# A change to a kernel

A Trainium2 kernel in Tile for eight cores. Each change is traced through the code before it is run; then its result is given, and at the end why.

## The inputs

From the reference program:

~~~python
kernel_name = 'mk_xattn_seq_d1_seqx_r2_9f31bb'
~~~

The reference program's inputs, by name, type and shape, before any split over the cores:

~~~text
x: bfloat16 [16, 512, 512]
ctx_1024: bfloat16 [16, 512, 512]
L0_xattn_wq: bfloat16 [512, 512]
L0_xattn_wk: bfloat16 [512, 512]
L0_xattn_wv: bfloat16 [512, 512]
L0_xattn_bq: bfloat16 [512]
L0_xattn_bk: bfloat16 [512]
L0_xattn_bv: bfloat16 [512]
L0_xattn_wo: bfloat16 [512, 512]
L0_xattn_bo: bfloat16 [512]
L0_xattn_ln1_g: bfloat16 [512]
L0_xattn_ln1_b: bfloat16 [512]
L0_xattn_ln2_g: bfloat16 [512]
L0_xattn_ln2_b: bfloat16 [512]
L0_xattn_w1: bfloat16 [512, 2048]
L0_xattn_b1: bfloat16 [2048]
L0_xattn_w2: bfloat16 [2048, 512]
L0_xattn_b2: bfloat16 [512]
~~~

## The kernel

This version passes the check below.

~~~python
from collections import deque
from contextlib import ExitStack
import ml_dtypes
import numpy as np
import concourse.bass as bass
import concourse.tile as tile
from concourse import mybir
from concourse.libnrt import PhysicalAddress, get_dma_mask_from_physical
from concourse.replica_groups import logical_to_physical_core_id
BF = mybir.dt.bfloat16
F32 = mybir.dt.float32
ACT = mybir.ActivationFunctionType
ALU = mybir.AluOpType
W = "L0_xattn_"
B, S, D, H, HD, FF = 2, 512, 512, 16, 32, 2048
NEG = -1e30
EPS = 1e-5
SCALE = 1.0 / 32.0 ** 0.5
SHIFT = 416.0
SUM_LO, SUM_HI = 1e-33, 1e36
def input_shard_spec():
    s = (("core_a", "core_b", "hbm"), None, None)
    return {"x": s, "ctx_1024": s}
def _tables():
    p = np.arange(128)
    t = np.zeros((128, 5 * 128 + 512), np.float32)
    t[:, 0:128] = np.eye(128)
    for r in range(4):
        for c in (128, 256):
            t[32 * r, c:c + 128] = -1.0
            t[32 * r + 27, c:c + 128] = SHIFT
        t[:, 384 + 32 * r + 27] = 1.0
        for i in range(26):
            d = p - 5 * i
            t[32 * r + 1 + i, 128:256] = np.where(d < 0, 0.0, 2.0 ** (25.0 * np.clip(d, 0, 5)))
            v = np.where((d >= 0) & (d < 5), -(2.0 ** (-25.0 * np.clip(d, 0, 4) - 10)), 0.0)
            t[:, 384 + 32 * r + 1 + i] = v
            t[32 * r + 1 + i, 512:640] = v
    t[:, 640:1152] = np.where(np.arange(512)[None, :] <= p[:, None] + 384, 0.0, NEG)
    return t.astype(ml_dtypes.bfloat16)
def _send_all(tc, every, mine, store):
    n = len(mine)
    with tc.collective(replica_groups=[list(range(8))], shared_outs=[e[:] for e in every], sems=n) as cc:
        for arm in tc.SwitchCoreId([mybir.EngineType.Pool, mybir.EngineType.SP], n=128):
            rank = arm.logical % 8
            base = arm.logical - rank
            dst = logical_to_physical_core_id(base, arm.node_id_4)
            pa = PhysicalAddress.from_phys(dst, node_id=arm.node_id_4)
            if rank == 0:
                cc.wait_entry_barrier(synchronizes=[e[:] for e in every])
                cnt = 0
                for r in range(1, 8):
                    src = logical_to_physical_core_id(base + r, arm.node_id_4)
                    cnt += get_dma_mask_from_physical(src, dst).bit_count()
                for i in range(n):
                    cc.wait_inc(cc.sems[i], cnt, acquire=[every[i][:]])
                    store(i)
            else:
                mask = get_dma_mask_from_physical(int(arm) % 128, dst)
                for i in range(n):
                    cc.remote_dma(every[i][:, rank - 1, :], mine[i][:], remote_sem=cc.sems[i],
                                  pid=pa.pnc, routing_id=pa.rid, dma_engine_mask=mask)
def kernel(tc, ins, outs):
    nc = tc.nc
    out = outs[0]
    x_in, c_in = ins["x"], ins["ctx_1024"]
    w = lambda n: ins[W + n]
    P = 128
    PE, ACTE, DVE = mybir.EngineType.PE, mybir.EngineType.Activation, mybir.EngineType.DVE
    with ExitStack() as st:
        def pool(name, bufs=1, **kw):
            return st.enter_context(tc.tile_pool(name=name, bufs=bufs, **kw))
        const = pool("const")
        work = pool("work", 2)
        ps_att = pool("ps_att", 1, space=bass.MemoryType.PSUM)
        ps_mm = pool("ps_mm", 2, space=bass.MemoryType.PSUM)
        ps_pv = pool("ps_pv", 1, space=bass.MemoryType.PSUM)
        ps_tr = pool("ps_tr", 1, space=bass.MemoryType.PSUM)
        mine = [const.tile([P, D], BF, name=f"mine{i}") for i in range(8)]
        x2 = [[const.tile([P, D], F32, name=f"x2_{b}_{t}") for t in range(4)] for b in range(B)]
        wo_t = const.tile([P, 4, D], BF, name="wo")
        w1_t = const.tile([P, 4, FF], BF, name="w1")
        w2_t = const.tile([P, 16, D], BF, name="w2")
        attn_st = st.enter_context(ExitStack())
        ap_ = attn_st.enter_context(tc.tile_pool(name="attn", bufs=1))
        raw_st = attn_st.enter_context(ExitStack())
        raw = raw_st.enter_context(tc.tile_pool(name="raw", bufs=1, side="right"))
        tok = lambda ap, b: ap[b].rearrange("(t p) d -> p t d", p=P)
        kxn = lambda ap: ap.rearrange("(k p) n -> p k n", p=P)
        ctx_t = [raw.tile([P, 4, D], BF, name=f"ctx{b}") for b in range(B)]
        x_t = [raw.tile([P, 4, D], BF, name=f"xin{b}") for b in range(B)]
        wk_t, wq_t, wv_t = (raw.tile([P, 4, D], BF, name=n) for n in ("wk", "wq", "wv"))
        consts = const.tile([P, 5 * P + 512], BF, name="consts")
        vecs = const.tile([40, P], BF, name="vecs")
        bob = const.tile([P, D], BF, name="bob")
        b2b = const.tile([P, D], BF, name="b2b")
        tab = nc.inline_tensor(_tables(), name="attn_tables")
        nc.scalar.dma_start(out=consts[:, 0:P], in_=tab[:, 0:P])
        for h in range(2):
            nc.sync.dma_start(out=x_t[0][:, 2 * h:2 * h + 2, :], in_=tok(x_in, 0)[:, 2 * h:2 * h + 2, :])
        for h in range(2):
            nc.scalar.dma_start(out=ctx_t[0][:, 2 * h:2 * h + 2, :], in_=tok(c_in, 0)[:, 2 * h:2 * h + 2, :])
        for h in range(2):
            cols = slice(256 * h, 256 * h + 256)
            nc.sync.dma_start(out=wk_t[:, :, cols], in_=kxn(w("wk"))[:, :, cols])
            nc.sync.dma_start(out=wq_t[:, :, cols], in_=kxn(w("wq"))[:, :, cols])
        row = 0
        for n, r in (("bq", 4), ("bv", 4), ("ln1_g", 4), ("ln1_b", 4), ("ln2_g", 4), ("ln2_b", 4), ("b1", 16)):
            nc.scalar.dma_start(out=vecs[row:row + r, :], in_=w(n).rearrange("(r p) -> r p", p=P))
            row += r
        nc.sync.dma_start(out=consts[:, P:], in_=tab[:, P:])
        nc.sync.dma_start(out=wv_t[:], in_=kxn(w("wv")))
        nc.sync.dma_start(out=ctx_t[1][:], in_=tok(c_in, 1))
        nc.sync.dma_start(out=x_t[1][:], in_=tok(x_in, 1))
        nc.sync.dma_start(out=wo_t[:], in_=kxn(w("wo")))
        nc.sync.dma_start(out=bob[:], in_=w("bo")[:].partition_broadcast(P))
        nc.sync.dma_start(out=b2b[:], in_=w("b2")[:].partition_broadcast(P))
        nc.sync.dma_start(out=w1_t[:], in_=kxn(w("w1")))
        nc.sync.dma_start(out=w2_t[:], in_=kxn(w("w2")))
        ident, umask, negsel, vcols, vT = (consts[:, i * P:(i + 1) * P] for i in range(5))
        cmask = consts[:, 5 * P:5 * P + 512]
        mhalf = const.tile([P, 1], F32, name="mhalf")
        nc.gpsimd.memset(mhalf[:], -0.5)
        negc = const.tile([P, 1], F32, name="negc")
        nc.gpsimd.memset(negc[:], -SHIFT * SCALE)
        ones = const.tile([P, 1], BF, name="ones")
        nc.gpsimd.memset(ones[:], 1.0)
        vt = [ap_.tile([P, 4, H, HD + 1], BF, name=f"v{b}") for b in range(B)]
        for b in range(B):
            nc.gpsimd.memset(vt[b][:, :, :, HD:HD + 1], 1.0)
        mx = [const.tile([P, P], BF, name=f"mx{i}") for i in range(2)]
        fb = attn_st.enter_context(tc.tile_pool(name="exact", bufs=1))
        mxs = fb.tile([P, 4, P], BF, name="mxs")
        vec = const.tile([P, 40], F32, name="vec")
        V_BQ, V_BV, V_G1, V_B1, V_G2, V_B2, V_FF = 0, 4, 8, 12, 16, 20, 24
        vcol = lambda base, i: vec[:, base + i:base + i + 1]
        recs = [const.tile([P, 8, 8], F32, name=f"recs{b}") for b in range(B)]
        kTs = [ap_.tile([P, 4, S], BF, name=f"kT{b}") for b in range(B)]
        qTs = [ap_.tile([P, 4, S], BF, name=f"qT{b}") for b in range(B)]
        oTs = [const.tile([P, 4, S], BF, name=f"oT{b}") for b in range(B)]
        kT, qT, oT = ([[t[:, g, :] for g in range(4)] for t in ts] for ts in (kTs, qTs, oTs))
        def ln_tile(src, dst, eng):
            s6 = work.tile([P, 6], F32, name="s6", bufs=4)
            mv = work.tile([P, 2], F32, name="mv", bufs=4)
            nc.vector.bn_stats(out=s6[:], in_=src)
            nc.vector.bn_aggr(out=mv[:], in_=s6[:])
            rstd = work.tile([P, 1], F32, name="rstd", bufs=4)
            nc.vector.tensor_scalar(out=rstd[:], in0=mv[:, 1:2], scalar1=EPS, scalar2=None, op0=ALU.add)
            nc.gpsimd.tensor_tensor(out=rstd[:], in0=rstd[:], in1=mhalf[:], op=ALU.pow)
            if eng is nc.vector:
                eng.tensor_scalar(out=dst, in0=src, scalar1=mv[:, 0:1], scalar2=rstd[:], op0=ALU.subtract, op1=ALU.mult)
                return
            nmr = work.tile([P, 1], F32, name="nmr", bufs=4)
            nc.vector.scalar_tensor_tensor(out=nmr[:], in0=mv[:, 0:1], scalar=-1.0, in1=rstd[:],
                                           op0=ALU.mult, op1=ALU.mult)
            affine(eng, dst, src, rstd[:], nmr[:])
        def transpose4(srcs, ps_pool, tag):
            ps = ps_pool.tile([P, 1024], BF, name=tag)
            for t, s in enumerate(srcs):
                nc.tensor.transpose(ps[:, t * P:(t + 1) * P], s, ident)
            return ps[:, 0:len(srcs) * P]
        def affine(eng, dst, src, scale, bias):
            if eng is nc.scalar:
                nc.scalar.activation(out=dst, in_=src, func=ACT.Identity, scale=scale, bias=bias)
            else:
                eng.tensor_scalar(out=dst, in0=src, scalar1=scale, scalar2=bias, op0=ALU.mult, op1=ALU.add)
        def copy(eng, dst, src):
            if eng is nc.scalar:
                nc.scalar.copy(out=dst, in_=src)
            else:
                eng.tensor_copy(out=dst, in_=src)
        ctxT = [[raw.tile([P, S], BF, name=f"ctxT{c}", bufs=2) for c in range(4)] for b in range(B)]
        xT = [[raw.tile([P, S], BF, name=f"xT{c}", bufs=2) for c in range(4)] for b in range(B)]
        xn = [[raw.tile([P, D], BF, name=f"xn{t}", bufs=1) for t in range(4)] for b in range(B)]
        spare = [(ps_tr, "tr"), (ps_mm, "mm"), (ps_pv, "pv"), (ps_mm, "mm")]
        def tr_ctx(b, c, where, eng):
            ps = transpose4([ctx_t[b][:, t, c * P:(c + 1) * P] for t in range(4)], *where)
            copy(eng, ctxT[b][c][:], ps)
        def ln_x(b, eng):
            for t in range(4):
                ln_tile(x_t[b][:, t, :], xn[b][t][:], eng)
            for t in range(4):
                nc.gpsimd.tensor_tensor(out=x2[b][t][:], in0=x_t[b][:, t, :], in1=bob[:], op=ALU.add)
        def tr_x(b, c, where, eng):
            ps = transpose4([xn[b][t][:, c * P:(c + 1) * P] for t in range(4)], *where)
            affine(eng, xT[b][c][:], ps, vcol(V_G1, c), vcol(V_B1, c))
        def gemm(lhs, rhs, n=4):
            ps = ps_mm.tile([P, 512], F32, name="mm")
            for k in range(n):
                nc.tensor.matmul(ps[:], lhsT=lhs(k), rhs=rhs(k), start=k == 0, stop=k == n - 1)
            return ps
        def proj_k(b, g):
            ps = gemm(lambda k: wk_t[:, k, g * P:(g + 1) * P], lambda k: ctxT[b][k][:])
            jk = work.tile([P, P], BF, name="jk")
            km = work.tile([P, 1], F32, name="km")
            nc.vector.tensor_scalar(out=jk[:], in0=ps[:, 0:P], scalar1=-1.0 / P, scalar2=0.0, op0=ALU.mult, op1=ALU.add,
                                    accum_out=km[:])
            nc.vector.tensor_scalar(out=kT[b][g], in0=ps[:], scalar1=km[:], scalar2=None, op0=ALU.add)
        def proj_q(b, g, eng=nc.vector):
            ps = gemm(lambda k: wq_t[:, k, g * P:(g + 1) * P], lambda k: xT[b][k][:])
            if eng is nc.scalar:
                eng.activation(out=qT[b][g], in_=ps[:], func=ACT.Identity, bias=vcol(V_BQ, g), scale=1.0)
            else:
                eng.tensor_scalar(out=qT[b][g], in0=ps[:], scalar1=vcol(V_BQ, g), scalar2=None, op0=ALU.add)
        def proj_v(b, t):
            ps = gemm(lambda k: ctxT[b][k][:, t * P:(t + 1) * P], lambda k: wv_t[:, k, :])
            nc.vector.tensor_copy(out=vt[b][:, t, :, 0:HD], in_=ps[:].rearrange("p (h e) -> p h e", h=H))
        rows = [slice(32 * r, 32 * r + 32) for r in range(4)]
        N_OF = [512, 384, 256, 128]
        def scores(ps, off, k, q, kt):
            for r in range(4):
                nc.tensor.matmul(ps[:, r, off:off + N_OF[kt]], lhsT=k[rows[r], kt * P:(kt + 1) * P],
                                 rhs=q[rows[r], kt * P:S], start=True, stop=False)
        def first_scores(ps, off, b, g):
            for r in range(4):
                nc.tensor.matmul(ps[:, r, off:off + P], lhsT=qT[b][g][rows[r], 0:P], rhs=kT[b][g][rows[r], 0:P],
                                 start=True, stop=False)
            for r in range(4):
                nc.tensor.matmul(ps[:, r, off:off + P], lhsT=vT[rows[r], :], rhs=umask[rows[r], :],
                                 start=False, stop=True)
            nc.vector.tensor_reduce(out=mx[g % 2][:].rearrange("p (r c) -> p r c", r=4)[:, :, 0:1],
                                    in_=ps[:, :, off:off + P], axis=mybir.AxisListType.X, op=ALU.max)
        def wall(ps, off, rhs, stop=True):
            for r in range(4):
                nc.tensor.matmul(ps[:, r, off:off + P], lhsT=umask[rows[r], :], rhs=rhs[rows[r], :],
                                 start=False, stop=stop)
        def expo(ps, n, name):
            pt = ap_.tile([P, 4, n], BF, name=name, bufs=2)
            nc.scalar.activation(out=pt[:], in_=ps[:, :, 0:n], func=ACT.Exp, scale=SCALE, bias=negc[:])
            return pt
        quads = [(b, g) for b in range(B) for g in range(4)]
        kq = lambda G: (kT[quads[G][0]][quads[G][1]], qT[quads[G][0]][quads[G][1]])
        pts = [[None] * 3 for _ in quads]
        mTs = [None] * 8
        osb = [None] * 8
        def max_T(G):
            ps = transpose4([mx[G % 2][:]], ps_tr, "tr")
            mTs[G] = work.tile([P, P], BF, name="mT")
            nc.vector.tensor_copy(out=mTs[G][:], in_=ps)
        def sec_first(G):
            ps = ps_att.tile([P, 4, 512], F32, name="att")
            first_scores(ps, 0, *quads[G])
        def sec_a(G):
            ps = ps_att.tile([P, 4, 512], F32, name="att")
            scores(ps, 0, *kq(G), 0)
            wall(ps, 0, mTs[G])
            pts[G][0] = expo(ps, 512, "ptA")
        def sec_b(G):
            ps = ps_att.tile([P, 4, 512], F32, name="att")
            scores(ps, 0, *kq(G), 1)
            wall(ps, 0, vT)
            if G + 1 < 8:
                first_scores(ps, 384, *quads[G + 1])
            pts[G][1] = expo(ps, 384, "ptB")
        def sec_c(G):
            ps = ps_att.tile([P, 4, 512], F32, name="att")
            scores(ps, 0, *kq(G), 2)
            wall(ps, 0, vT)
            scores(ps, 256, *kq(G), 3)
            wall(ps, 256, vT)
            pts[G][2] = expo(ps, 384, "ptC")
        def pt_block(p, r, qt, kt):
            if kt < 2:
                return p[kt][:, r, (qt - kt) * P:(qt - kt + 1) * P]
            return p[2][:, r, (qt - 2) * P:(qt - 1) * P] if kt == 2 else p[2][:, r, 256:384]
        def pv(v, p, ob, half, rec):
            ps = ps_pv.tile([P, 2, 4, HD + 1], F32, name="pv")
            for q2 in range(2):
                qt = 2 * half + q2
                for r in range(4):
                    for kt in range(qt + 1):
                        nc.tensor.matmul(ps[:, q2, r, :], lhsT=pt_block(p, r, qt, kt), rhs=v(kt, r),
                                         start=kt == 0, stop=kt == qt)
            pv_ = ps[:].rearrange("p a b e -> p (a b) e")
            nc.vector.reciprocal(out=rec, in_=pv_[:, :, HD])
            nc.vector.tensor_tensor(out=ob[:, 2 * half:2 * half + 2, :].rearrange("p a (h e) -> p (a h) e", h=4),
                                    in0=pv_[:, :, 0:HD], in1=rec.unsqueeze(2).to_broadcast([P, 8, HD]), op=ALU.mult)
        def do_pv(G, half):
            b, g = quads[G]
            if half == 0:
                osb[G] = ap_.tile([P, 4, P], BF, name="osb", bufs=2)
            pv(lambda kt, r: vt[b][:, kt, 4 * g + r, :], pts[G], osb[G], half, recs[b][:, 2 * g + half, :])
        def out_T(dst, bias, ob):
            ps = transpose4([ob[:, t, :] for t in range(4)], ps_tr, "tr")
            nc.vector.tensor_scalar(out=dst, in0=ps, scalar1=bias, scalar2=None, op0=ALU.add)
        def do_out_T(G):
            b, g = quads[G]
            out_T(oT[b][g], vcol(V_BV, g), osb[G])
        def exact_quad(b, g):
            kx = fb.tile([P, S], BF, name="kx")
            qx = fb.tile([P, S], BF, name="qx")
            vx = fb.tile([P, 4, 4, HD + 1], BF, name="vx")
            bx = fb.tile([P, 1], F32, name="bx")
            ox = fb.tile([P, S], BF, name="ox")
            nc.vector.tensor_copy(out=kx[:], in_=kTs[b][:, bass.ds(g, 1), :].rearrange("p a s -> p (a s)"))
            nc.vector.tensor_copy(out=qx[:], in_=qTs[b][:, bass.ds(g, 1), :].rearrange("p a s -> p (a s)"))
            nc.vector.tensor_copy(out=vx[:], in_=vt[b][:, :, bass.ds(4 * g, 4), :])
            nc.vector.tensor_copy(out=bx[:], in_=vec[:, bass.ds(V_BV + g, 1)])
            for qt in range(4):
                n = (qt + 1) * P
                ps = ps_att.tile([P, 4, 512], F32, name="att")
                for r in range(4):
                    nc.tensor.matmul(ps[:, r, 0:n], lhsT=qx[rows[r], qt * P:(qt + 1) * P],
                                     rhs=kx[rows[r], 0:n], start=True, stop=True)
                for r in range(4):
                    jl = fb.tile([P, 512], BF, name="jl")
                    nc.vector.tensor_tensor_reduce(
                        out=jl[:, 0:n], in0=ps[:, r, 0:n], in1=cmask[:, 384 - qt * P:384 - qt * P + n],
                        scale=1.0, scalar=-3e38, op0=ALU.add, op1=ALU.max, accum_out=mxs[:, qt, 32 * r:32 * r + 1])
            mT = fb.tile([P, S], BF, name="mTs")
            nc.vector.tensor_copy(out=mT[:], in_=transpose4([mxs[:, t, :] for t in range(4)], ps_tr, "tr"))
            p = []
            for kts in ((0,), (1,), (2, 3)):
                ps = ps_att.tile([P, 4, 512], F32, name="att")
                off = 0
                for kt in kts:
                    scores(ps, off, kx, qx, kt)
                    wall(ps, off, mT[:, kt * P:(kt + 1) * P], stop=kt == 3)
                    if kt < 3:
                        for r in range(4):
                            nc.tensor.matmul(ps[:, r, off + P:off + N_OF[kt]], lhsT=negsel[rows[r], :],
                                             rhs=mT[rows[r], (kt + 1) * P:S], start=False, stop=True)
                    off += N_OF[kt]
                pt = fb.tile([P, 4, off], BF, name=f"px{kts[0]}")
                nc.scalar.activation(out=pt[:], in_=ps[:, :, 0:off], func=ACT.Exp, scale=SCALE, bias=negc[:])
                p.append(pt)
            ob = fb.tile([P, 4, P], BF, name="obx")
            for half in range(2):
                rec = fb.tile([P, 8], F32, name="recx")
                pv(lambda kt, r: vx[:, kt, r, :], p, ob, half, rec[:])
            out_T(ox[:], bx[:], ob)
            nc.vector.tensor_copy(out=oTs[b][:, bass.ds(g, 1), :].rearrange("p a s -> p (a s)"), in_=ox[:])
        def flag(b):
            r = recs[b][:].rearrange("p a b -> p (a b)")
            t1 = work.tile([P, 64], F32, name="t1", bufs=1)
            t2 = work.tile([P, 64], F32, name="t2", bufs=1)
            bad = work.tile([P, 1], BF, name="bad", bufs=1)
            nc.vector.tensor_scalar(out=t1[:], in0=r, scalar1=1.0 / SUM_HI, scalar2=None, op0=ALU.is_lt)
            nc.vector.scalar_tensor_tensor(out=t2[:], in0=r, scalar=1.0 / SUM_LO, in1=t1[:], op0=ALU.is_gt, op1=ALU.add,
                                           accum_out=bad[:])
            ps = ps_tr.tile([P, 512], F32, name="tr")
            nc.tensor.matmul(ps[0:1, 0:1], lhsT=bad[:], rhs=ones[:], start=True, stop=True)
            fl = work.tile([1, 1], mybir.dt.int32, name="fl")
            nc.vector.tensor_copy(fl[:], ps[0:1, 0:1])
            return fl
        def fallback(b, fl):
            v = nc.values_load(fl[0:1, 0:1], min_val=0, max_val=128 * 64)
            with tc.If(v != 0, preferred_fallthrough_block=False, name=f"exact{b}"):
                with tc.For_i(0, 4, 1) as g:
                    exact_quad(b, g)
        hT = [[const.tile([P, S], BF, name=f"hT{c}", bufs=1) for c in range(4)] for b in range(B)]
        hn = [None, None]
        def out_proj(b, t):
            if t == 0:
                hn[b] = [work.tile([P, D], BF, name="h", bufs=4) for _ in range(4)]
            ps = gemm(lambda g: oTs[b][:, g, t * P:(t + 1) * P], lambda g: wo_t[:, g, :])
            nc.vector.tensor_tensor(out=x2[b][t][:], in0=ps[:], in1=x2[b][t][:], op=ALU.add)
            ln_tile(x2[b][t][:], hn[b][t][:], nc.scalar if b and t < 3 else nc.vector)
        def tr_h(b, c, where, eng):
            ps = transpose4([hn[b][t][:, c * P:(c + 1) * P] for t in range(4)], *where)
            affine(eng, hT[b][c][:], ps, vcol(V_G2, c), vcol(V_B2, c))
            nc.gpsimd.tensor_tensor(out=x2[b][c][:], in0=x2[b][c][:], in1=b2b[:], op=ALU.add)
        gts = [[None] * 16 for _ in range(B)]
        def ffn1(b, f):
            ps = gemm(lambda c: w1_t[:, c, f * P:(f + 1) * P], lambda c: hT[b][c][:])
            gf = late.tile([P, S], BF, name="gf", bufs=20)
            nc.scalar.activation(out=gf[:], in_=ps[:], func=ACT.Gelu, bias=vcol(V_FF, f), scale=1.0)
            gts[b][f] = gf
        acc = {}
        def ffn2(b, t, part):
            if part == 0:
                acc[b, t] = ps_mm.tile([P, 512], F32, name="mm")
            ps = acc[b, t]
            for f in range(4 * part, 4 * part + 4):
                nc.tensor.matmul(ps[:], lhsT=gts[b][f][:, t * P:(t + 1) * P], rhs=w2_t[:, f, :],
                                 start=f == 0, stop=f == 15)
            if part == 3:
                nc.vector.tensor_tensor(out=mine[b * 4 + t][:], in0=ps[:], in1=x2[b][t][:], op=ALU.add)
        fill = deque()
        done = set()
        pv_done = set()
        def put(key, fn, *a):
            fill.append((key, fn, a))
        def pump(n):
            for _ in range(min(n, len(fill))):
                key, fn, a = fill.popleft()
                fn(*a)
                done.add(key)
        def ensure(key):
            while key not in done:
                pump(1)
        with tc.manual_schedule(engines={PE}):
            ln_x(0, nc.vector)
            for c in range(4):
                tr_ctx(0, c, spare[c], nc.scalar)
            proj_k(0, 0)
            vps = ps_tr.tile([P, 1024], BF, name="tr")
            nc.tensor.transpose(vps[:, 0:40], vecs[:], ident[0:40, 0:40])
            nc.vector.tensor_copy(out=vec[:], in_=vps[:, 0:40])
            for c in range(4):
                tr_x(0, c, spare[(1, 2, 3, 0)[c]], nc.scalar if c % 2 else nc.vector)
            proj_q(0, 0, nc.scalar)
            for t in mx:
                nc.gpsimd.tensor_copy(t[:], vcols)
            sec_first(0)
            proj_k(0, 1)
            proj_q(0, 1, nc.scalar)
            max_T(0)
            proj_v(0, 0)
            for q in range(4):
                nc.gpsimd.tensor_copy(mxs[:, q, :], vcols)
            for t in range(1, 4):
                put(f"v0{t}", proj_v, 0, t)
            for g in (2, 3):
                put(f"k0{g}", proj_k, 0, g)
                put(f"q0{g}", proj_q, 0, g)
            ln_x(1, nc.gpsimd)
            both = lambda fn, *a: [fn(1, c, spare[0], nc.vector) for c in a]
            put("c0", both, tr_ctx, 0, 1)
            put("c1", both, tr_ctx, 2, 3)
            put("x0", both, tr_x, 0, 1)
            put("x1", both, tr_x, 2, 3)
            for i in range(4):
                for key, fn, n in (("k", proj_k, i), ("q", proj_q, i)):
                    put(f"{key}1{n}", fn, 1, n)
                if i < 2:
                    for t in (2 * i, 2 * i + 1):
                        put(f"v1{t}", proj_v, 1, t)
            def need(G):
                if G < 8:
                    ensure("q%d%d" % quads[G])
            done.update(("q01", "q00"))
            def quad(G, n):
                b, g = quads[G]
                sec_a(G)
                if G and G - 1 not in pv_done:
                    if quads[G - 1][1] == 0:
                        ensure(f"v{quads[G - 1][0]}3")
                    do_pv(G - 1, 1)
                pump(n)
                if G == 5:
                    fallback(0, flags[0])
                    out_proj(0, 0)
                    out_proj(0, 1)
                need(G + 1)
                sec_b(G)
                if G and G - 1 not in pv_done:
                    do_out_T(G - 1)
                if G == 4:
                    flags.append(flag(0))
                if G == 5:
                    out_proj(0, 2)
                    out_proj(0, 3)
                pump(n)
                sec_c(G)
                if G < 7:
                    max_T(G + 1)
                if g == 0:
                    ensure(f"v{b}1")
                do_pv(G, 0)
                pump(n)
            flags = []
            for G in range(6):
                quad(G, 1)
            pump(100)
            raw_st.close()
            late = st.enter_context(tc.tile_pool(name="late", bufs=1, side="right", reuse_waits="tile"))
            do_pv(5, 1)
            for c in range(4):
                tr_h(0, c, spare[c % 2], nc.scalar if c % 2 else nc.vector)
            for f in range(16):
                ffn1(0, f)
                if f == 2:
                    do_out_T(5)
            for t in range(4):
                for p in range(4):
                    put(f"f2{t}{p}", ffn2, 0, t, p)
            pv_done.add(5)
            for G in (6, 7):
                quad(G, 1)
            do_pv(7, 1)
            pump(1)
            do_out_T(7)
            fl = flag(1)
            pump(4)
            fallback(1, fl)
            for t in range(4):
                out_proj(1, t)
            pump(100)
            attn_st.close()
            land = st.enter_context(tc.tile_pool(name="land", bufs=1, reuse_waits="tile"))
            every = [land.tile([P, 7, D], BF, name=f"every{i}") for i in range(8)]
            for c in range(4):
                tr_h(1, c, spare[c % 2], nc.scalar if c % 2 else nc.vector)
            for f in range(16):
                ffn1(1, f)
            for t in range(4):
                for p in range(4):
                    ffn2(1, t, p)
        ov = out.rearrange("(r b) (t p) d -> b t p r d", b=B, p=P)
        def store(i):
            o = ov[i // 4, i % 4]
            nc.sync.dma_start(out=o[:, 0:1, :], in_=mine[i][:].unsqueeze(1))
            nc.sync.dma_start(out=o[:, 1:8, :], in_=every[i][:])
        _send_all(tc, every, mine, store)
~~~

## The check

Each version is built for the chip and then run in the instruction-level simulator with its race detector on. The run must end, and the outputs must be finite and agree with the reference within bounds. A version can fail by a data race, a semaphore race, a deadlock, NaN or inf, wrong values, a read of memory that it has not written, or a refusal by the build. The simulator fills memory that was never written with NaN and refuses most reads of bytes that still belong to an earlier tile. Tile gives a tile its slot at its first write; tiles of one tag take their slots in the order in which the code first writes them, while other ready work may be reordered; a deadlock over slots is found when the kernel is built. The race detector takes semaphore waits and drains, with what follows from them, as order. Queue order serves between TensorE's matmuls and transposes, except in the row-tile case below; on another engine it does not order a compute instruction's write after an earlier compute instruction's read, whatever the distance. It also counts as data races, when nothing orders them, two engines on one PSUM bank and 32-partition quadrant, reads included; two matmuls from different row tiles of one tiling mode into one bank and quadrant; and two Pool instructions in which different Q7 cores both read or both write the same 16 partitions, the cores being counted from each operand's start partition. A wait on an engine's compute instruction covers its earlier compute instructions. Most reads of SBUF or PSUM bytes last written under another tensor's name are refused, padding included.

## Change 1, to the kernel above

~~~diff
--- before.py
+++ after.py
@@ -73,9 +73,7 @@
         const = pool("const")
         work = pool("work", 2)
         ps_att = pool("ps_att", 1, space=bass.MemoryType.PSUM)
-        ps_mm = pool("ps_mm", 2, space=bass.MemoryType.PSUM)
-        ps_pv = pool("ps_pv", 1, space=bass.MemoryType.PSUM)
-        ps_tr = pool("ps_tr", 1, space=bass.MemoryType.PSUM)
+        ps_mm = pool("ps_mm", 4, space=bass.MemoryType.PSUM)
         mine = [const.tile([P, D], BF, name=f"mine{i}") for i in range(8)]
         x2 = [[const.tile([P, D], F32, name=f"x2_{b}_{t}") for t in range(4)] for b in range(B)]
         wo_t = const.tile([P, 4, D], BF, name="wo")
@@ -91,10 +89,16 @@
         x_t = [raw.tile([P, 4, D], BF, name=f"xin{b}") for b in range(B)]
         wk_t, wq_t, wv_t = (raw.tile([P, 4, D], BF, name=n) for n in ("wk", "wq", "wv"))
         consts = const.tile([P, 5 * P + 512], BF, name="consts")
-        vecs = const.tile([40, P], BF, name="vecs")
+        vecs = [const.tile([n, P], BF, name=f"vecs{n}") for n in (16, 24)]
         bob = const.tile([P, D], BF, name="bob")
         b2b = const.tile([P, D], BF, name="b2b")
         tab = nc.inline_tensor(_tables(), name="attn_tables")
+        for half, names in enumerate(((("ln1_g", 4), ("ln1_b", 4), ("bq", 4), ("bv", 4)),
+                                      (("ln2_g", 4), ("ln2_b", 4), ("b1", 16)))):
+            row = 0
+            for n, r in names:
+                nc.gpsimd.dma_start(out=vecs[half][row:row + r, :], in_=w(n).rearrange("(r p) -> r p", p=P))
+                row += r
         nc.scalar.dma_start(out=consts[:, 0:P], in_=tab[:, 0:P])
         for h in range(2):
             nc.sync.dma_start(out=x_t[0][:, 2 * h:2 * h + 2, :], in_=tok(x_in, 0)[:, 2 * h:2 * h + 2, :])
@@ -104,10 +108,6 @@
             cols = slice(256 * h, 256 * h + 256)
             nc.sync.dma_start(out=wk_t[:, :, cols], in_=kxn(w("wk"))[:, :, cols])
             nc.sync.dma_start(out=wq_t[:, :, cols], in_=kxn(w("wq"))[:, :, cols])
-        row = 0
-        for n, r in (("bq", 4), ("bv", 4), ("ln1_g", 4), ("ln1_b", 4), ("ln2_g", 4), ("ln2_b", 4), ("b1", 16)):
-            nc.scalar.dma_start(out=vecs[row:row + r, :], in_=w(n).rearrange("(r p) -> r p", p=P))
-            row += r
         nc.sync.dma_start(out=consts[:, P:], in_=tab[:, P:])
         nc.sync.dma_start(out=wv_t[:], in_=kxn(w("wv")))
         nc.sync.dma_start(out=ctx_t[1][:], in_=tok(c_in, 1))
@@ -123,6 +123,8 @@
         nc.gpsimd.memset(mhalf[:], -0.5)
         negc = const.tile([P, 1], F32, name="negc")
         nc.gpsimd.memset(negc[:], -SHIFT * SCALE)
+        warm = const.tile([P, 1], F32, name="warm")
+        nc.scalar.activation(out=warm[:], in_=negc[:], func=ACT.Exp)
         ones = const.tile([P, 1], BF, name="ones")
         nc.gpsimd.memset(ones[:], 1.0)
         vt = [ap_.tile([P, 4, H, HD + 1], BF, name=f"v{b}") for b in range(B)]
@@ -131,9 +133,9 @@
         mx = [const.tile([P, P], BF, name=f"mx{i}") for i in range(2)]
         fb = attn_st.enter_context(tc.tile_pool(name="exact", bufs=1))
         mxs = fb.tile([P, 4, P], BF, name="mxs")
-        vec = const.tile([P, 40], F32, name="vec")
-        V_BQ, V_BV, V_G1, V_B1, V_G2, V_B2, V_FF = 0, 4, 8, 12, 16, 20, 24
-        vcol = lambda base, i: vec[:, base + i:base + i + 1]
+        vec = [const.tile([P, n], F32, name=f"vec{n}") for n in (16, 24)]
+        V_G1, V_B1, V_BQ, V_BV, V_G2, V_B2, V_FF = 0, 4, 8, 12, 16, 20, 24
+        vcol = lambda base, i: vec[base // 16][:, base % 16 + i:base % 16 + i + 1]
         recs = [const.tile([P, 8, 8], F32, name=f"recs{b}") for b in range(B)]
         kTs = [ap_.tile([P, 4, S], BF, name=f"kT{b}") for b in range(B)]
         qTs = [ap_.tile([P, 4, S], BF, name=f"qT{b}") for b in range(B)]
@@ -154,8 +156,8 @@
             nc.vector.scalar_tensor_tensor(out=nmr[:], in0=mv[:, 0:1], scalar=-1.0, in1=rstd[:],
                                            op0=ALU.mult, op1=ALU.mult)
             affine(eng, dst, src, rstd[:], nmr[:])
-        def transpose4(srcs, ps_pool, tag):
-            ps = ps_pool.tile([P, 1024], BF, name=tag)
+        def transpose4(srcs, ps=None):
+            ps = ps or ps_mm.tile([P, 1024], BF, name="mm")
             for t, s in enumerate(srcs):
                 nc.tensor.transpose(ps[:, t * P:(t + 1) * P], s, ident)
             return ps[:, 0:len(srcs) * P]
@@ -172,17 +174,31 @@
         ctxT = [[raw.tile([P, S], BF, name=f"ctxT{c}", bufs=2) for c in range(4)] for b in range(B)]
         xT = [[raw.tile([P, S], BF, name=f"xT{c}", bufs=2) for c in range(4)] for b in range(B)]
         xn = [[raw.tile([P, D], BF, name=f"xn{t}", bufs=1) for t in range(4)] for b in range(B)]
-        spare = [(ps_tr, "tr"), (ps_mm, "mm"), (ps_pv, "pv"), (ps_mm, "mm")]
-        def tr_ctx(b, c, where, eng):
-            ps = transpose4([ctx_t[b][:, t, c * P:(c + 1) * P] for t in range(4)], *where)
+        def tr_ctx(b, c, eng):
+            ps = transpose4([ctx_t[b][:, t, c * P:(c + 1) * P] for t in range(4)])
             copy(eng, ctxT[b][c][:], ps)
-        def ln_x(b, eng):
+        def ln_x0():
             for t in range(4):
-                ln_tile(x_t[b][:, t, :], xn[b][t][:], eng)
+                ln_tile(x_t[0][:, t, :], xn[0][t][:], nc.vector)
+        def ln_x1_stats():
+            mv = work.tile([P, 4, 2], F32, name="mv4", bufs=1)
+            ve = work.tile([P, 4], F32, name="ve4", bufs=1)
+            nm = work.tile([P, 4], F32, name="nm4", bufs=1)
             for t in range(4):
-                nc.gpsimd.tensor_tensor(out=x2[b][t][:], in0=x_t[b][:, t, :], in1=bob[:], op=ALU.add)
-        def tr_x(b, c, where, eng):
-            ps = transpose4([xn[b][t][:, c * P:(c + 1) * P] for t in range(4)], *where)
+                s6 = work.tile([P, 6], F32, name="s6", bufs=4)
+                nc.vector.bn_stats(out=s6[:], in_=x_t[1][:, t, :])
+                nc.vector.bn_aggr(out=mv[:, t, :], in_=s6[:])
+            nc.vector.tensor_scalar(out=ve[:], in0=mv[:, :, 1], scalar1=EPS, scalar2=None, op0=ALU.add)
+            nc.vector.tensor_scalar(out=nm[:], in0=mv[:, :, 0], scalar1=-1.0, scalar2=None, op0=ALU.mult)
+            nc.gpsimd.tensor_tensor(out=ve[:], in0=ve[:], in1=mhalf[:].to_broadcast([P, 4]), op=ALU.pow)
+            nc.gpsimd.tensor_tensor(out=nm[:], in0=nm[:], in1=ve[:], op=ALU.mult)
+            for t in range(4):
+                affine(nc.gpsimd, xn[1][t][:], x_t[1][:, t, :], ve[:, t:t + 1], nm[:, t:t + 1])
+            for b in range(B):
+                for t in range(4):
+                    nc.gpsimd.tensor_tensor(out=x2[b][t][:], in0=x_t[b][:, t, :], in1=bob[:], op=ALU.add)
+        def tr_x(b, c, eng):
+            ps = transpose4([xn[b][t][:, c * P:(c + 1) * P] for t in range(4)])
             affine(eng, xT[b][c][:], ps, vcol(V_G1, c), vcol(V_B1, c))
         def gemm(lhs, rhs, n=4):
             ps = ps_mm.tile([P, 512], F32, name="mm")
@@ -234,7 +250,7 @@
         mTs = [None] * 8
         osb = [None] * 8
         def max_T(G):
-            ps = transpose4([mx[G % 2][:]], ps_tr, "tr")
+            ps = transpose4([mx[G % 2][:]])
             mTs[G] = work.tile([P, P], BF, name="mT")
             nc.vector.tensor_copy(out=mTs[G][:], in_=ps)
         def sec_first(G):
@@ -263,8 +279,8 @@
             if kt < 2:
                 return p[kt][:, r, (qt - kt) * P:(qt - kt + 1) * P]
             return p[2][:, r, (qt - 2) * P:(qt - 1) * P] if kt == 2 else p[2][:, r, 256:384]
-        def pv(v, p, ob, half, rec):
-            ps = ps_pv.tile([P, 2, 4, HD + 1], F32, name="pv")
+        def pv(v, p, ob, half, rec, ps=None):
+            ps = ps or ps_mm.tile([P, 2, 4, HD + 1], F32, name="mm")
             for q2 in range(2):
                 qt = 2 * half + q2
                 for r in range(4):
@@ -280,8 +296,8 @@
             if half == 0:
                 osb[G] = ap_.tile([P, 4, P], BF, name="osb", bufs=2)
             pv(lambda kt, r: vt[b][:, kt, 4 * g + r, :], pts[G], osb[G], half, recs[b][:, 2 * g + half, :])
-        def out_T(dst, bias, ob):
-            ps = transpose4([ob[:, t, :] for t in range(4)], ps_tr, "tr")
+        def out_T(dst, bias, ob, ps=None):
+            ps = transpose4([ob[:, t, :] for t in range(4)], ps)
             nc.vector.tensor_scalar(out=dst, in0=ps, scalar1=bias, scalar2=None, op0=ALU.add)
         def do_out_T(G):
             b, g = quads[G]
@@ -295,7 +311,7 @@
             nc.vector.tensor_copy(out=kx[:], in_=kTs[b][:, bass.ds(g, 1), :].rearrange("p a s -> p (a s)"))
             nc.vector.tensor_copy(out=qx[:], in_=qTs[b][:, bass.ds(g, 1), :].rearrange("p a s -> p (a s)"))
             nc.vector.tensor_copy(out=vx[:], in_=vt[b][:, :, bass.ds(4 * g, 4), :])
-            nc.vector.tensor_copy(out=bx[:], in_=vec[:, bass.ds(V_BV + g, 1)])
+            nc.vector.tensor_copy(out=bx[:], in_=vec[0][:, bass.ds(V_BV + g, 1)])
             for qt in range(4):
                 n = (qt + 1) * P
                 ps = ps_att.tile([P, 4, 512], F32, name="att")
@@ -308,7 +324,7 @@
                         out=jl[:, 0:n], in0=ps[:, r, 0:n], in1=cmask[:, 384 - qt * P:384 - qt * P + n],
                         scale=1.0, scalar=-3e38, op0=ALU.add, op1=ALU.max, accum_out=mxs[:, qt, 32 * r:32 * r + 1])
             mT = fb.tile([P, S], BF, name="mTs")
-            nc.vector.tensor_copy(out=mT[:], in_=transpose4([mxs[:, t, :] for t in range(4)], ps_tr, "tr"))
+            nc.vector.tensor_copy(out=mT[:], in_=transpose4([mxs[:, t, :] for t in range(4)], ps_att.tile([P, 4096], BF, name="att")))
             p = []
             for kts in ((0,), (1,), (2, 3)):
                 ps = ps_att.tile([P, 4, 512], F32, name="att")
@@ -327,8 +343,9 @@
             ob = fb.tile([P, 4, P], BF, name="obx")
             for half in range(2):
                 rec = fb.tile([P, 8], F32, name="recx")
-                pv(lambda kt, r: vx[:, kt, r, :], p, ob, half, rec[:])
-            out_T(ox[:], bx[:], ob)
+                pv(lambda kt, r: vx[:, kt, r, :], p, ob, half, rec[:],
+                   ps_att.tile([P, 2, 4, HD + 1], F32, name="att"))
+            out_T(ox[:], bx[:], ob, ps_att.tile([P, 4096], BF, name="att"))
             nc.vector.tensor_copy(out=oTs[b][:, bass.ds(g, 1), :].rearrange("p a s -> p (a s)"), in_=ox[:])
         def flag(b):
             r = recs[b][:].rearrange("p a b -> p (a b)")
@@ -338,7 +355,7 @@
             nc.vector.tensor_scalar(out=t1[:], in0=r, scalar1=1.0 / SUM_HI, scalar2=None, op0=ALU.is_lt)
             nc.vector.scalar_tensor_tensor(out=t2[:], in0=r, scalar=1.0 / SUM_LO, in1=t1[:], op0=ALU.is_gt, op1=ALU.add,
                                            accum_out=bad[:])
-            ps = ps_tr.tile([P, 512], F32, name="tr")
+            ps = ps_mm.tile([P, 512], F32, name="mm")
             nc.tensor.matmul(ps[0:1, 0:1], lhsT=bad[:], rhs=ones[:], start=True, stop=True)
             fl = work.tile([1, 1], mybir.dt.int32, name="fl")
             nc.vector.tensor_copy(fl[:], ps[0:1, 0:1])
@@ -356,8 +373,8 @@
             ps = gemm(lambda g: oTs[b][:, g, t * P:(t + 1) * P], lambda g: wo_t[:, g, :])
             nc.vector.tensor_tensor(out=x2[b][t][:], in0=ps[:], in1=x2[b][t][:], op=ALU.add)
             ln_tile(x2[b][t][:], hn[b][t][:], nc.scalar if b and t < 3 else nc.vector)
-        def tr_h(b, c, where, eng):
-            ps = transpose4([hn[b][t][:, c * P:(c + 1) * P] for t in range(4)], *where)
+        def tr_h(b, c, eng):
+            ps = transpose4([hn[b][t][:, c * P:(c + 1) * P] for t in range(4)])
             affine(eng, hT[b][c][:], ps, vcol(V_G2, c), vcol(V_B2, c))
             nc.gpsimd.tensor_tensor(out=x2[b][c][:], in0=x2[b][c][:], in1=b2b[:], op=ALU.add)
         gts = [[None] * 16 for _ in range(B)]
@@ -390,20 +407,24 @@
             while key not in done:
                 pump(1)
         with tc.manual_schedule(engines={PE}):
-            ln_x(0, nc.vector)
+            def load_vec(h, n):
+                vps = ps_mm.tile([P, 1024], BF, name="mm")
+                nc.tensor.transpose(vps[:, 0:n], vecs[h][:], ident[0:n, 0:n])
+                nc.vector.tensor_copy(out=vec[h][:], in_=vps[:, 0:n])
+            ln_x0()
             for c in range(4):
-                tr_ctx(0, c, spare[c], nc.scalar)
+                tr_ctx(0, c, nc.scalar)
+            load_vec(0, 16)
+            tr_x(0, 0, nc.vector)
             proj_k(0, 0)
-            vps = ps_tr.tile([P, 1024], BF, name="tr")
-            nc.tensor.transpose(vps[:, 0:40], vecs[:], ident[0:40, 0:40])
-            nc.vector.tensor_copy(out=vec[:], in_=vps[:, 0:40])
-            for c in range(4):
-                tr_x(0, c, spare[(1, 2, 3, 0)[c]], nc.scalar if c % 2 else nc.vector)
-            proj_q(0, 0, nc.scalar)
+            tr_x(0, 1, nc.scalar)
+            tr_x(0, 2, nc.vector)
+            tr_x(0, 3, nc.scalar)
             for t in mx:
                 nc.gpsimd.tensor_copy(t[:], vcols)
+            proj_q(0, 0, nc.scalar)
+            proj_k(0, 1)
             sec_first(0)
-            proj_k(0, 1)
             proj_q(0, 1, nc.scalar)
             max_T(0)
             proj_v(0, 0)
@@ -414,8 +435,8 @@
             for g in (2, 3):
                 put(f"k0{g}", proj_k, 0, g)
                 put(f"q0{g}", proj_q, 0, g)
-            ln_x(1, nc.gpsimd)
-            both = lambda fn, *a: [fn(1, c, spare[0], nc.vector) for c in a]
+            both = lambda fn, *a: [fn(1, c, nc.vector) for c in a]
+            put("vec1", load_vec, 1, 24)
             put("c0", both, tr_ctx, 0, 1)
             put("c1", both, tr_ctx, 2, 3)
             put("x0", both, tr_x, 0, 1)
@@ -460,14 +481,16 @@
                 do_pv(G, 0)
                 pump(n)
             flags = []
-            for G in range(6):
+            quad(0, 1)
+            ln_x1_stats()
+            for G in range(1, 6):
                 quad(G, 1)
             pump(100)
             raw_st.close()
             late = st.enter_context(tc.tile_pool(name="late", bufs=1, side="right", reuse_waits="tile"))
             do_pv(5, 1)
             for c in range(4):
-                tr_h(0, c, spare[c % 2], nc.scalar if c % 2 else nc.vector)
+                tr_h(0, c, nc.scalar if c % 2 else nc.vector)
             for f in range(16):
                 ffn1(0, f)
                 if f == 2:
@@ -491,7 +514,7 @@
             land = st.enter_context(tc.tile_pool(name="land", bufs=1, reuse_waits="tile"))
             every = [land.tile([P, 7, D], BF, name=f"every{i}") for i in range(8)]
             for c in range(4):
-                tr_h(1, c, spare[c % 2], nc.scalar if c % 2 else nc.vector)
+                tr_h(1, c, nc.scalar if c % 2 else nc.vector)
             for f in range(16):
                 ffn1(1, f)
             for t in range(4):
~~~

### Trace

1. Hunks in order.
 - Pools: `ps_pv` and `ps_tr` go; `ps_mm` grows from 2 to 4 buffers.
 - `vecs` splits into 16 and 24 rows, loaded from the gpsimd queue instead of scalar.
 - New `warm` tile and Exp activation.
 - `vec` splits, with new base offsets and a new `vcol`.
 - `transpose4`, `pv` and `out_T` take an optional `ps`; the default is tag `mm`.
 - `ln_x` becomes `ln_x0` and `ln_x1_stats`, with tiles `mv4`, `ve4`, `nm4`; all `x2` preloads move into the latter.
 - `max_T` and `flag` use `mm`; `exact_quad` uses `att` throughout.
 - `load_vec` is called early for half 0 and queued as `vec1` for half 1; the prologue is reordered.
 - `ln_x1_stats()` runs after `quad(0, 1)`.

2. PSUM space. `att` is [128, 4, 512] fp32, 8192 bytes, four banks. `mm` has four slots; its largest tiles, [P,512] F32 and [P,1024] BF, are 2048 bytes, one bank each. 4 + 4 = 8 banks, all that exist. The pv tile, 2·4·33·4 = 1056 bytes, is padded to a bank. `ps_att.tile([P, 4096], BF)` is 8192 bytes, the same as the slot. Fits.

3. Does any removed name survive? `spare`, `where`, `ps_tr`, `ps_pv` and `ln_x` are replaced at each use: `fn(1, c, nc.vector)` matches `tr_ctx(b, c, eng)` and `tr_x(b, c, eng)`; both `tr_h` calls drop the slot argument; `exact_quad` reads `vec[0]`. No stale call is left.

4. Offsets. Half 0 loads ln1_g, ln1_b, bq, bv at rows 0, 4, 8, 12; the bases are `V_G1, V_B1, V_BQ, V_BV = 0, 4, 8, 12`. Half 1 loads ln2_g, ln2_b, b1 at 0, 4, 8; bases 16, 20, 24 give `base // 16` = 1 and `base % 16` = 0, 4, 8. For f = 15 the column is 23 of 24. In the loop `V_BV + g` runs 12 to 15 of 16. All indices match their rows.

5. Are the vectors written before use? `load_vec(0, 16)` precedes `tr_x(0, 0, ...)`, the first `vcol` reader. `vec1` stands in `fill` before `c0`. Half 1 is first read by `tr_h(0, ...)`, after `pump(100)` has emptied the queue. The transposes use `ident[0:n, 0:n]` with K = 16 or 24, bf16 out and in, all from row 0, so no second row tile of that mode enters the bank.

6. Could `mm` slots deadlock, PE being in code order? The long holder is `acc[b, t]`. In quad 6: f200 takes a slot, f201 follows, then max_T(7), pv(6,0), f202; in quad 7 pv(6,1), f203 ends it. Three others pass. Next out_T(6), then f210 holds; pv(7,0), f211, pv(7,1), f212, out_T(7) and the flag matmul come before f213. Four other tiles while one slot is held: a strict rotation would give the flag acc's slot and close a cycle, since f213 comes later on PE.

7. Is the rotation strict? In the version before, with two slots, `pump(4)` ends with f222 holding an acc, and four `out_proj` gemms come before f223. Strict rotation over two slots would have blocked the second gemm for ever, yet that version builds. So slots go to whichever is free; pv(7,0) is released by its DVE readers, independent of the flag. Three free slots suffice. This also covers `out_proj(1, t)` with acc[0,2] held.

8. Inside `fallback(1)`, acc is held across the If, but `exact_quad` takes only `att` tiles. Run one g: four score tiles, a transpose tile for `mT`, three exponent tiles, two pv tiles, one out_T tile, all from one slot. Each is allocated after the previous one's readers (tensor_tensor_reduce, tensor_copy, activation, reciprocal and multiply, tensor_scalar) are in the code, and none of those readers needs a later `att` tile. `transpose4` writes 512 bf16 = 1024 bytes, and pv 1056 bytes: one bank each. No cycle, no row beyond a bank. Before each reuse the readers are waited on, so row-tile scores and full-array transposes are separated.

9. Accumulation bits: in pv each (q2, r) group completes before the next `start=kt == 0` clears the bank. The completed data stay, as the Trainium skill says under PSUM that only bits are cleared. Groups held in `acc` own their bank, so no foreign start reaches it.

10. Is `xn[1]` written before it is read, with `bufs=1`? The queue begins v01, v02, v03, k02, q02, k03, q03, vec1, c0, c1, x0. Quad 0 pumps three, v01 to v03; `need(1)` finds q01 done and `ensure("v01")` is met. Then `ln_x1_stats()` writes `xn[1][t]`. x0 is pumped only afterwards. The slot of `xn[0][t]` is released by `tr_x(0, c)`, all in the prologue. Ordered.

11. `x2` is filled in the same function, from `x_t[b]` and `bob`, and first read by `out_proj(0, 0)` at G = 5. `x_t` belongs to `raw`, closed after quad 5, and `late` uses tile waits. Bytes and reader agree.

12. The arithmetic: `ve` = var + eps from `mv[:, :, 1]`, [P,4] with step 2; pow −0.5 with `mhalf[:].to_broadcast([P, 4])`; `nm` = −mean·rstd; affine = x·rstd − mean·rstd. Equal to the old form. Pool operands are SBUF only and all start at partition 0, so each Q7 core stays on its own 16 partitions. The DVE-to-Pool handovers go through Tile tiles. `ve[:, t:t + 1]` is an fp32 scalar, legal.

13. `warm`: negc is memset by gpsimd before the activation; exp(−73.5) is about 1e-32, finite. Nobody reads `warm`, and it is its own tile. Default bias and scale are used; how the builder supplies the default bias is not printed, and the other Exp calls pass `negc`.

14. `ps = ps or ps_mm.tile(...)` relies on a tile object being truthy; its class is not shown, and nothing printed makes it falsy.

15. gpsimd DMAs have no cast and no transpose: bf16 to bf16 by the same access pattern as before, now on SWDGE. Row slices 0:4 … 8:24 tile both halves fully, so the transposes read no unwritten row.

16. SBUF peak: const about 83.7 KB, work 6.3, attn 47.4, exact 18.5, raw 49.2, near 205,000 bytes against about 212,800. Growth is under 1 KB (second vecs 256 bytes, a few 32-byte tiles). The margin stays above 5 KiB.

17. Weighing: no certain fault appears. The riskiest new access is the flag, pv and out_T tiles taking `mm` while `acc` is held on a PE order fixed by code; the free-slot allocation shown by the four `out_proj` gemms, and the three remaining slots, close it. The small remainder lies in the builder's view of `ps or` and of the default bias. The forecast is that the version should pass.

Verdict before the run: it passes the check (chance of passing: 83 in 100).

### Result

The version passed the check.

## Why change 1 passed

A near version deadlocked:

~~~text
concourse.bass_interp.DeadlockException: Deadlock detected!
Tile mm_1990 (needed by I-1915, BassTileConditionalBlock from kernel.py::364) is waiting for a slot of tag 'mm' (without tag= or offset=, a tile's tag is its name) of pool 'ps_mm' (bufs=4); only 1 of that tag's slots is held (by mm_1888), but this control-flow block can't start until as many are free as its body uses.
If the tiles on a line above must be live at the same time, raise bufs= for their tag or give some of them another tag.
Core 0, ins I-2110, InstMatmult from kernel.py::206 deadlocked waiting for instruction I-2104, InstTensorCopy from kernel.py::348 to complete in instruction I-2110
[cut]
~~~

From that version to this one:

~~~diff
--- before.py
+++ after.py
@@ -157,6 +157,6 @@
                                            op0=ALU.mult, op1=ALU.mult)
             affine(eng, dst, src, rstd[:], nmr[:])
-        def transpose4(srcs):
-            ps = ps_mm.tile([P, 1024], BF, name="mm")
+        def transpose4(srcs, ps=None):
+            ps = ps or ps_mm.tile([P, 1024], BF, name="mm")
             for t, s in enumerate(srcs):
                 nc.tensor.transpose(ps[:, t * P:(t + 1) * P], s, ident)
@@ -280,6 +280,6 @@
                 return p[kt][:, r, (qt - kt) * P:(qt - kt + 1) * P]
             return p[2][:, r, (qt - 2) * P:(qt - 1) * P] if kt == 2 else p[2][:, r, 256:384]
-        def pv(v, p, ob, half, rec):
-            ps = ps_mm.tile([P, 2, 4, HD + 1], F32, name="mm")
+        def pv(v, p, ob, half, rec, ps=None):
+            ps = ps or ps_mm.tile([P, 2, 4, HD + 1], F32, name="mm")
             for q2 in range(2):
                 qt = 2 * half + q2
@@ -297,6 +297,6 @@
                 osb[G] = ap_.tile([P, 4, P], BF, name="osb", bufs=2)
             pv(lambda kt, r: vt[b][:, kt, 4 * g + r, :], pts[G], osb[G], half, recs[b][:, 2 * g + half, :])
-        def out_T(dst, bias, ob):
-            ps = transpose4([ob[:, t, :] for t in range(4)])
+        def out_T(dst, bias, ob, ps=None):
+            ps = transpose4([ob[:, t, :] for t in range(4)], ps)
             nc.vector.tensor_scalar(out=dst, in0=ps, scalar1=bias, scalar2=None, op0=ALU.add)
         def do_out_T(G):
@@ -325,5 +325,5 @@
                         scale=1.0, scalar=-3e38, op0=ALU.add, op1=ALU.max, accum_out=mxs[:, qt, 32 * r:32 * r + 1])
             mT = fb.tile([P, S], BF, name="mTs")
-            nc.vector.tensor_copy(out=mT[:], in_=transpose4([mxs[:, t, :] for t in range(4)]))
+            nc.vector.tensor_copy(out=mT[:], in_=transpose4([mxs[:, t, :] for t in range(4)], ps_att.tile([P, 4096], BF, name="att")))
             p = []
             for kts in ((0,), (1,), (2, 3)):
@@ -344,6 +344,7 @@
             for half in range(2):
                 rec = fb.tile([P, 8], F32, name="recx")
-                pv(lambda kt, r: vx[:, kt, r, :], p, ob, half, rec[:])
-            out_T(ox[:], bx[:], ob)
+                pv(lambda kt, r: vx[:, kt, r, :], p, ob, half, rec[:],
+                   ps_att.tile([P, 2, 4, HD + 1], F32, name="att"))
+            out_T(ox[:], bx[:], ob, ps_att.tile([P, 4096], BF, name="att"))
             nc.vector.tensor_copy(out=oTs[b][:, bass.ds(g, 1), :].rearrange("p a s -> p (a s)"), in_=ox[:])
         def flag(b):
~~~

The weak place is `fallback(1, fl)`. By then the queue has run f213, f220, f221 and f222 in `pump(4)`. So `acc[0, 2]` holds one `mm` slot, and its last matmuls, f223, come only after the If and the four `out_proj` calls in the fixed TensorE order.

In the near version one pass of `exact_quad` wrote four `mm` tiles: the `mT` transpose, two `pv` halves and `out_T`. The message gives the deciding rule: a control-flow block cannot start until as many slots are free as its body uses. It reports `bufs=4`, with only `mm_1888` holding one. Four needed against three free would block the If. The blocked matmul waits for the `tensor_copy` into `oTs`, which fits an `out_proj` gemm, so f223 could never be reached. That `mm_1888` is `acc[0, 2]` is likely; the message does not say so.

Here `ps_att.tile([P, 4096], BF, name="att")` and the `pv` argument `ps_att.tile([P, 2, 4, HD + 1], F32, name="att")` put all four into `att`. The body needs no `mm` slot, and `att` is not held across the block: the activation of `sec_c(7)` releases it. Before the change the separate `ps_tr` and `ps_pv` pools protected this place.

On a chip. No chip run of this version is shown, and a pass in the simulator leaves that open.

The trace in hindsight. The forecast was right. Step 8 decided it: `acc` is held across the If, and "`exact_quad` takes only `att` tiles". It lacked the block's rule on free slots, which the message supplies.

One step is false. Step 16: "const about 83.7 KB" and "near 205,000 bytes". `hT[b][c]` shares the tag `hT{c}` with `bufs=1`, so it takes 4,096 bytes; const recounts to about 79,900 and the peak to about 201,300. The fit still holds.

Steps 13 and 14 rested on unprinted behaviour, the default activation bias and the truth value of a tile; the pass settles both for the build and simulator. Step 7's free-slot inference is borne out by the build.

To carry over. When a change merges PSUM pools into one tag, count the slots that a conditional or loop body uses in it, and check that this many are free at the block's start, given accumulators whose last matmuls come later in the fixed TensorE order.
